# Rework of the destination-record scatter: direct unrolled indirect stores from `pay` and `pos`, four completion semaphores, and a two-phase split in place of three

A Trainium2 kernel in raw Bass, reviewed for correctness before it was run.

## The reference

~~~python
import numpy as np
import jax
import jax.numpy as jnp
def _softmax(x, axis=-1):
    return jax.nn.softmax(x, axis=axis)
def _gelu(x):
    return jax.nn.gelu(x, approximate=True)
def _silu(x):
    return jax.nn.silu(x)
def _sigmoid(x):
    return jax.nn.sigmoid(x)
def _layernorm(x, axis=-1, eps=1e-05):
    m = jnp.mean(x, axis=axis, keepdims=True)
    v = jnp.var(x, axis=axis, keepdims=True)
    return (x - m) / jnp.sqrt(v + eps)
def _scatter_add(tgt, idx, src, axis=0):
    return tgt.at[idx].add(src)
def _segment_sum(src, seg, n):
    return jax.ops.segment_sum(src, seg, n)
kernel_name = 'mk_gnn_preln_d2_gnn_r16_51bd5f'
def setup_inputs(seed: int=0):
    np.random.seed(seed)
    _w = jnp.asarray
    def _rec_inputs():
        import jax
        import jax.numpy as jnp
        _gk = jax.random.key(seed)
        x = -0.0005121 + 1.001 * jax.random.normal(jax.random.fold_in(_gk, 1), (6250, 128), jnp.float32)
        src = jax.random.randint(jax.random.fold_in(_gk, 2), (100000,), 0, 6250, jnp.int32)
        dst = jnp.minimum((6250 * jax.random.uniform(jax.random.fold_in(_gk, 3), (100000,)) ** 2.0).astype(jnp.int32), 99999)
        _o = jnp.argsort(dst, stable=True)
        src = src[_o]
        dst = dst[_o]
        return (x, src, dst)
    x, src, dst = _rec_inputs()
    def _L0_gnn_setup():
        import jax, jax.numpy as jnp
        import numpy as np
        N = 25000
        E = 25000
        D = 128
        H = 3
        NEG_SLOPE = 0.2
        BN_EPS = 1e-05
        def _gatv2(x, edge_index, Wl, bl, Wr, br, att, bias):
            n = x.shape[0]
            h, d = att.shape
            loops = jnp.arange(n)
            src = jnp.concatenate([edge_index[0], loops])
            dst = jnp.concatenate([edge_index[1], loops])
            xl = (x @ Wl + bl).reshape(n, h, d)
            xr = (x @ Wr + br).reshape(n, h, d)
            e = jax.nn.leaky_relu(xl[src] + xr[dst], NEG_SLOPE)
            score = jnp.einsum('ehd,hd->eh', e, att)
            m = jax.ops.segment_max(score, dst, num_segments=n)
            ex = jnp.exp(score - m[dst])
            denom = jax.ops.segment_sum(ex, dst, num_segments=n)
            alpha = ex / denom[dst]
            out = jax.ops.segment_sum(alpha[:, :, None] * xl[src], dst, num_segments=n)
            return out.reshape(n, h * d) + bias
        def _batchnorm(x, gamma, beta):
            mu = jnp.mean(x, axis=0)
            var = jnp.var(x, axis=0)
            return gamma * (x - mu) * jax.lax.rsqrt(var + BN_EPS) + beta
        key = jax.random.key(seed)
        ks = iter(jax.random.split(key, 32))
        s = 0.1
        p = {}
        p['x'] = jax.random.normal(next(ks), (N, D), jnp.float32)
        p['edge_index'] = jax.random.randint(next(ks), (2, E), 0, N, jnp.int64)
        for i in (1, 2):
            p[f'Wl{i}'] = s * jax.random.normal(next(ks), (D, H * D), jnp.float32)
            p[f'bl{i}'] = jnp.zeros((H * D,), jnp.float32)
            p[f'Wr{i}'] = s * jax.random.normal(next(ks), (D, H * D), jnp.float32)
            p[f'br{i}'] = jnp.zeros((H * D,), jnp.float32)
            p[f'att{i}'] = s * jax.random.normal(next(ks), (H, D), jnp.float32)
            p[f'bc{i}'] = jnp.zeros((H * D,), jnp.float32)
            p[f'g{i}'] = jnp.ones((D,), jnp.float32)
            p[f'be{i}'] = jnp.zeros((D,), jnp.float32)
        p['W1'] = s * jax.random.normal(next(ks), (H * D, D), jnp.float32)
        p['b1'] = jnp.zeros((D,), jnp.float32)
        p['W2'] = s * jax.random.normal(next(ks), (2 * H * D, D), jnp.float32)
        p['b2'] = jnp.zeros((D,), jnp.float32)
        return p
    _L0_gnn_all = _L0_gnn_setup()
    _L0_gnn_in = {k: v for k, v in _L0_gnn_all.items() if k in ('Wl1', 'bl1', 'Wr1', 'br1', 'att1', 'bc1', 'g1', 'be1', 'Wl2', 'bl2', 'Wr2', 'br2', 'att2', 'bc2', 'g2', 'be2', 'W1', 'b1', 'W2', 'b2')}
    del _L0_gnn_all
    def _L1_gnn_setup():
        import jax, jax.numpy as jnp
        import numpy as np
        N_NODES = 3125
        N_EDGES = 50000
        D_MODEL = 128
        N_HEAD = 8
        key = jax.random.key(seed)
        k1, k2, k3, k4, k5 = jax.random.split(key, 5)
        scale = 1.0 / np.sqrt(D_MODEL)
        return {'embeds': jax.random.normal(k1, (N_NODES, D_MODEL), dtype=jnp.float32), 'edge_index': jax.random.randint(k2, (2, N_EDGES), 0, N_NODES, dtype=jnp.int64), 'qTrans': jax.random.normal(k3, (D_MODEL, D_MODEL), dtype=jnp.float32) * scale, 'kTrans': jax.random.normal(k4, (D_MODEL, D_MODEL), dtype=jnp.float32) * scale, 'vTrans': jax.random.normal(k5, (D_MODEL, D_MODEL), dtype=jnp.float32) * scale, 'ln_scale': jnp.ones((D_MODEL,), dtype=jnp.float32), 'ln_bias': jnp.zeros((D_MODEL,), dtype=jnp.float32)}
    _L1_gnn_all = _L1_gnn_setup()
    _L1_gnn_in = {k: v for k, v in _L1_gnn_all.items() if k in ('qTrans', 'kTrans', 'vTrans', 'ln_scale', 'ln_bias')}
    del _L1_gnn_all
    return {'x': x, 'src': src, 'dst': dst, 'L0_gnn_Wl1': _L0_gnn_in['Wl1'], 'L0_gnn_bl1': _L0_gnn_in['bl1'], 'L0_gnn_Wr1': _L0_gnn_in['Wr1'], 'L0_gnn_br1': _L0_gnn_in['br1'], 'L0_gnn_att1': _L0_gnn_in['att1'], 'L0_gnn_bc1': _L0_gnn_in['bc1'], 'L0_gnn_g1': _L0_gnn_in['g1'], 'L0_gnn_be1': _L0_gnn_in['be1'], 'L0_gnn_Wl2': _L0_gnn_in['Wl2'], 'L0_gnn_bl2': _L0_gnn_in['bl2'], 'L0_gnn_Wr2': _L0_gnn_in['Wr2'], 'L0_gnn_br2': _L0_gnn_in['br2'], 'L0_gnn_att2': _L0_gnn_in['att2'], 'L0_gnn_bc2': _L0_gnn_in['bc2'], 'L0_gnn_g2': _L0_gnn_in['g2'], 'L0_gnn_be2': _L0_gnn_in['be2'], 'L0_gnn_W1': _L0_gnn_in['W1'], 'L0_gnn_b1': _L0_gnn_in['b1'], 'L0_gnn_W2': _L0_gnn_in['W2'], 'L0_gnn_b2': _L0_gnn_in['b2'], 'L1_gnn_qTrans': _L1_gnn_in['qTrans'], 'L1_gnn_kTrans': _L1_gnn_in['kTrans'], 'L1_gnn_vTrans': _L1_gnn_in['vTrans'], 'L1_gnn_ln_scale': _L1_gnn_in['ln_scale'], 'L1_gnn_ln_bias': _L1_gnn_in['ln_bias']}
def reference(x, src, dst, L0_gnn_Wl1, L0_gnn_bl1, L0_gnn_Wr1, L0_gnn_br1, L0_gnn_att1, L0_gnn_bc1, L0_gnn_g1, L0_gnn_be1, L0_gnn_Wl2, L0_gnn_bl2, L0_gnn_Wr2, L0_gnn_br2, L0_gnn_att2, L0_gnn_bc2, L0_gnn_g2, L0_gnn_be2, L0_gnn_W1, L0_gnn_b1, L0_gnn_W2, L0_gnn_b2, L1_gnn_qTrans, L1_gnn_kTrans, L1_gnn_vTrans, L1_gnn_ln_scale, L1_gnn_ln_bias):
    import jax
    import jax.numpy as jnp
    def _L0_gnn_ref(x, edge_index, Wl1, bl1, Wr1, br1, att1, bc1, g1, be1, Wl2, bl2, Wr2, br2, att2, bc2, g2, be2, W1, b1, W2, b2):
        import jax, jax.numpy as jnp
        import numpy as np
        N = 25000
        E = 25000
        D = 128
        H = 3
        NEG_SLOPE = 0.2
        BN_EPS = 1e-05
        def _gatv2(x, edge_index, Wl, bl, Wr, br, att, bias):
            n = x.shape[0]
            h, d = att.shape
            loops = jnp.arange(n)
            src = jnp.concatenate([edge_index[0], loops])
            dst = jnp.concatenate([edge_index[1], loops])
            xl = (x @ Wl + bl).reshape(n, h, d)
            xr = (x @ Wr + br).reshape(n, h, d)
            e = jax.nn.leaky_relu(xl[src] + xr[dst], NEG_SLOPE)
            score = jnp.einsum('ehd,hd->eh', e, att)
            m = jax.ops.segment_max(score, dst, num_segments=n)
            ex = jnp.exp(score - m[dst])
            denom = jax.ops.segment_sum(ex, dst, num_segments=n)
            alpha = ex / denom[dst]
            out = jax.ops.segment_sum(alpha[:, :, None] * xl[src], dst, num_segments=n)
            return out.reshape(n, h * d) + bias
        def _batchnorm(x, gamma, beta):
            mu = jnp.mean(x, axis=0)
            var = jnp.var(x, axis=0)
            return gamma * (x - mu) * jax.lax.rsqrt(var + BN_EPS) + beta
        x_in = _gatv2(x, edge_index, Wl1, bl1, Wr1, br1, att1, bc1)
        h = _batchnorm(x_in @ W1 + b1, g1, be1)
        h = jax.nn.relu(h)
        h2 = _gatv2(h, edge_index, Wl2, bl2, Wr2, br2, att2, bc2)
        out = jnp.concatenate([h2, x_in], axis=1) @ W2 + b2
        out = _batchnorm(out, g2, be2)
        return jax.nn.relu(out)
    def _L1_gnn_ref(embeds, edge_index, qTrans, kTrans, vTrans, ln_scale, ln_bias):
        import jax, jax.numpy as jnp
        import numpy as np
        N_NODES = 3125
        N_EDGES = 50000
        D_MODEL = 128
        N_HEAD = 8
        rows = edge_index[0]
        cols = edge_index[1]
        n, d = embeds.shape
        e = rows.shape[0]
        h = N_HEAD
        hd = d // h
        rowEmbeds = embeds[rows]
        colEmbeds = embeds[cols]
        q = (rowEmbeds @ qTrans).reshape(e, h, hd)
        k = (colEmbeds @ kTrans).reshape(e, h, hd)
        v = (colEmbeds @ vTrans).reshape(e, h, hd)
        att = jnp.einsum('ehd,ehd->eh', q, k)
        att = jnp.clip(att, -10.0, 10.0)
        expAtt = jnp.exp(att)
        attNorm = jax.ops.segment_sum(expAtt, rows, num_segments=n)[rows]
        att = expAtt / (attNorm + 1e-08)
        resEdges = (att[:, :, None] * v).reshape(e, d)
        res = jax.ops.segment_sum(resEdges, rows, num_segments=n)
        res = res + embeds
        mu = jnp.mean(res, axis=-1, keepdims=True)
        var = jnp.var(res, axis=-1, keepdims=True)
        out = (res - mu) * jax.lax.rsqrt(var + 1e-06) * ln_scale + ln_bias
        return out
    edge_index = jnp.stack([src, dst])
    h = jnp.maximum(_layernorm(x, axis=-1), 0.0)
    x = x + _L0_gnn_ref(h, edge_index, L0_gnn_Wl1, L0_gnn_bl1, L0_gnn_Wr1, L0_gnn_br1, L0_gnn_att1, L0_gnn_bc1, L0_gnn_g1, L0_gnn_be1, L0_gnn_Wl2, L0_gnn_bl2, L0_gnn_Wr2, L0_gnn_br2, L0_gnn_att2, L0_gnn_bc2, L0_gnn_g2, L0_gnn_be2, L0_gnn_W1, L0_gnn_b1, L0_gnn_W2, L0_gnn_b2)
    h = jnp.maximum(_layernorm(x, axis=-1), 0.0)
    x = x + _L1_gnn_ref(h, edge_index, L1_gnn_qTrans, L1_gnn_kTrans, L1_gnn_vTrans, L1_gnn_ln_scale, L1_gnn_ln_bias)
    return x
_drawn_inputs = setup_inputs
def setup_inputs(seed=0):
    import zlib
    import numpy as np
    out = dict(_drawn_inputs(seed))
    spreads = {'L0_gnn_bl1': (0.0, 0.39),
     'L0_gnn_br1': (0.0, 0.342),
     'L0_gnn_bc1': (0.0, 0.8),
     'L0_gnn_g1': (1.0, 0.2),
     'L0_gnn_be1': (0.0, 0.1),
     'L0_gnn_bl2': (0.0, 0.581),
     'L0_gnn_br2': (0.0, 0.531),
     'L0_gnn_bc2': (0.0, 0.8),
     'L0_gnn_g2': (1.0, 0.2),
     'L0_gnn_be2': (0.0, 0.1),
     'L0_gnn_b1': (0.0, 0.8),
     'L0_gnn_b2': (0.0, 0.8),
     'L1_gnn_ln_scale': (1.0, 0.2),
     'L1_gnn_ln_bias': (0.0, 0.1)}
    factors = {}
    for name, (base, spread) in spreads.items():
        noise = np.random.default_rng([zlib.crc32(name.encode()), seed]).standard_normal(out[name].shape)
        drawn = base * np.exp(spread * noise) if base else spread * noise
        out[name] = jnp.asarray(drawn.astype(out[name].dtype))
    for name, factor in factors.items():
        out[name] = (out[name] * factor).astype(out[name].dtype)
    return out
~~~

## The kernel before

This version passed the check below.

Parts that the change does not touch are left out, as marked.

~~~python
from contextlib import ExitStack
import concourse.bass as bass
from concourse import mybir
F32 = mybir.dt.float32
BF16 = mybir.dt.bfloat16
I32 = mybir.dt.int32
ALU = mybir.AluOpType
ACT = mybir.ActivationFunctionType
AX_X = mybir.AxisListType.X
PE, DVE = mybir.EngineType.PE, mybir.EngineType.DVE
ds = bass.ds
P = 128
N, D = 6250, 128
E = 100000
H = 3
HD = H * D
DW = D + 2
HE = H * DW
NB = -(-N // P)
NPAD = NB * P
TAIL = N - (NB - 1) * P
EC = 125
COLS = E // EC
CU = 8
RROWS = COLS // CU
TURNS = COLS // CU // 2
RANK_TURNS = TURNS * 41 // 50
NORM_TURNS = TURNS * 45 // 50
PAD_KEY = 16384
SLOTROW = 1024
TG = SLOTROW // P
TILES = P * TG
SLOTS = TILES * P
G = 4
GS = 2
GROUPS = -(-((E + N + NB * (GS * P - 1)) // (GS * P)) // 16) * 16
T_DST = GROUPS * GS
CT = 16
CG = CT // GS
CROW = CT + 1
CR = H * CROW
SPARE = NB * HE
T_SRC = -(-((E + NB * (P - 1)) // P) // (2 * G)) * 2 * G
assert max(T_DST, T_SRC) <= TILES and GROUPS <= 512
BLOCK_BITS = 6
assert NB <= 1 << BLOCK_BITS and G * BLOCK_BITS <= 24 and TILES % G == 0
LH = 8
KV = 2 * D
VW = D + LH
BIG = 3.0e38
SLOPE = 0.2
NODE_W = max((NB + 1) * HE, 2 * NPAD + NB * VW)
WORK_W = 14200
class Order:
    def __init__(self, eng, sem):
        self.eng, self.sem, self.n = eng, sem, 0
    def __call__(self, ins):
        ins.then_inc(self.sem, 1)
        self.n += 1
        self.eng.wait_ge(self.sem, self.n)
        return self.n
def later(g, n=1):
    return not isinstance(g, int) or g >= n
def reused(j):
    return later(j)
def snapped(eng, value):
    return value if isinstance(value, int) else eng.snap(value)
def pipeline(eng, groups, stages, unroll=2, number=False):
    ahead, behind = max(lead for lead, _ in stages), min(lead for lead, _ in stages)
    def at(turn, s):
        numbers = {}
        for lead, fn in stages:
            q = s + lead
            if isinstance(turn, int) and not 0 <= unroll * turn + q < groups:
                continue
            if not number:
                fn(turn + q // unroll, q % unroll)
                continue
            if q not in numbers:
                numbers[q] = snapped(eng, unroll * turn + q)
            fn(turn + q // unroll, q % unroll, numbers[q])
    first = -(-(unroll - behind) // unroll)
    last = (groups - ahead) // unroll
    for t in range(-ahead, unroll * first):
        at(t // unroll, t % unroll)
    with eng.Fori(first, last) as i:
        for s in range(unroll):
            at(i, s)
    for t in range(unroll * last, groups - behind):
        at(t // unroll, t % unroll)
class Carver:
    def __init__(self, area):
        self.area, self.at = area, 0
# ... lines 94 to 98 left out
class Core:
    def __init__(self, nc, ctx):
        self.nc, self.ctx = nc, ctx
        def sb(name, shape, dt):
            return ctx.enter_context(nc.sbuf_tensor(name, shape, dt))
# ... lines 104 to 118 left out
        self.lower = sb("lower", [P, P], F32)
        self.pay = sb("pay", [EC, COLS, 2], I32)
        self.pos_s = sb("pos_s", [EC, COLS], I32)
        self.gather_col = sb("gather_col", [P, TILES], I32)
        self.lo_col = sb("lo_col", [P, TILES], F32)
        self.block_row = sb("block_row", [1, TILES // G], I32)
        self.from_col = sb("from_col", [1, GROUPS], I32)
        self.into_col = sb("into_col", [1, GROUPS], I32)
        self.stays = sb("stays", [P, GROUPS], F32)
        self.psum = ctx.enter_context(nc.psum_tensor("bank", [P, 8 * 512], F32))
        self.bank = [self.psum[:, i * 512:(i + 1) * 512] for i in range(8)]
        def dram(name, shape, dt):
            return nc.dram_tensor(name, shape, dt, kind="Internal").ap()
# ... lines 132 to 142 left out
    def sem(self, name):
        s = self.nc.alloc_semaphore(name)
        self.passing.append(s)
        return s
    def gather_sem(self, name):
        return self.ctx.enter_context(self.nc.semaphore(name))
    def recycle(self):
# ... lines 150 to 154 left out
        for s in self.passing:
            self.nc.release_semaphore(s)
        self.passing = []
def constants(k, io):
# ... lines 159 to 164 left out
    with nc.Block() as block:
        @block.gpsimd
        def _(pool):
            nc.gpsimd.iota(row_i, pattern=[[1, P]], base=0, channel_multiplier=0).then_inc(made, 1)
            nc.gpsimd.iota(part_i, pattern=[[1, 1]], base=0, channel_multiplier=1).then_inc(made, 1)
            nc.gpsimd.iota(tile_i, pattern=[[1, TG]], base=0, channel_multiplier=TG).then_inc(made, 1)
            nc.gpsimd.iota(k.node_i[:, :], pattern=[[P, NB]], base=0, channel_multiplier=1).then_inc(made, 1)
        @block.vector
        def _(dve):
# ... lines 174 to 190 left out
        def _(sp):
            sp.wait_ge(filled, 2)
            for rec, fill in ((k.rec_d, fill_d), (k.rec_s, fill_s)):
                sp.dma_start(rec.rearrange("(p s) f -> p (s f)", p=P), fill).then_inc(stored, 16)
            sp.wait_ge(stored, 32)
def sort_by_dst(k, io, beside):
# ... lines 197 to 212 left out
    HALF = CU // 2
# ... lines 214 to 274 left out
    HU = 8
# ... lines 276 to 332 left out
    with nc.Block() as block:
        @block.sync
        def _(sp):
            def load_keys(j, s):
                h = 2 * j + s
                if reused(j):
                    sp.wait_ge(peered, h - 1)
                at = h * (HALF * EC)
# ... lines 341 to 345 left out
        def _(act):
            def copy_table(j, s):
# ... lines 348 to 352 left out
                if later(c, 2):
                    act.wait_ge(looked, c - 1)
                nc.scalar.copy(table[s], run).then_inc(copied, 1)
            pipeline(act, COLS, [(0, copy_table)])
            beside.on_scalar(act)
        @block.tensor
        def _(pe):
            nc.tensor.matmul(run, k.ident[:, :], table0, start=True, stop=True).then_inc(inited, 1)
            pe.wait_ge(inited, 1)
            def look_up(j, s):
                h = 2 * j + s
                pe.wait_ge(ohT_ready, h + 1)
                for u in range(HALF):
# ... lines 366 to 369 left out
                    nc.tensor.matmul(run, oh_lo[s][:, u, :], oh_hi[s][:, u, 0:NB], start=False, stop=True,
                                     skip_group_check=True).then_inc(updated, 1)
                    nc.tensor.matmul(look[u], oh_loT[s][:, u * EC:(u + 1) * EC], table[u % 2],
                                     start=True, stop=True).then_inc(looked, 1)
            pipeline(pe, halves, [(0, look_up)])
            beside.on_tensor(pe)
        @block.vector
        def _(dve):
# ... lines 378 to 383 left out
            def one_hots(j, s):
                h = 2 * j + s
                if reused(j):
                    dve.wait_ge(updated, HALF * h - HALF)
                    dve.wait_ge(summed, HALF * h - HALF)
                one_hot_rows(oh_lo[s], lo, ahead[0], P)
                one_hot_rows(oh_hi[s], hi, ahead[0], NB)
            def key_columns(j, s):
                h = 2 * j + s
                if reused(j):
                    dve.wait_ge(looked, HALF * h - HALF)
                dve.wait_ge(bc_ready[s], 32 * j + 32)
                nc.vector.tensor_scalar(oh_loT[s], lo_bc[s], k.part_f[:, 0:1], None, ALU.is_equal).then_inc(ohT_ready, 1)
            def count_peers(j, s):
                h = 2 * j + s
                if reused(j):
                    dve.wait_ge(ranked, h - 1)
                for u in range(HALF):
                    c = ahead[u]
                    last = nc.vector.scalar_tensor_tensor(out=junk_e[s][u], in0=key_bc[s][0:EC, u * EC:(u + 1) * EC],
                                                          scalar=key["dst"][:, ds(c, 1)], in1=k.lower[0:EC, 0:EC],
                                                          op0=ALU.is_equal, op1=ALU.mult, accum_out=peers[s][:, u:u + 1])
                last.then_inc(peered, 1)
            def read_table(u):
                def fn(j, s):
                    h = 2 * j + s
                    if u == 0 and later(h):
                        dve.wait_ge(summed, here[0])
                    if u == 0 and later(h, 2):
                        dve.wait_ge(ranked, h - 1)
                    dve.wait_ge(looked, here[u + 1])
                    nc.vector.scalar_tensor_tensor(out=junk_m[u], in0=look[u], scalar=1.0, in1=oh_hi[s][:, u, 0:NB],
                                                   op0=ALU.mult, op1=ALU.mult, accum_out=before[s][:, u:u + 1]
                                                   ).then_inc(summed, 1)
                return fn
            def slots(j, s):
                h = 2 * j + s
                dve.wait_ge(summed, here[HALF])
                dve.wait_ge(peered, h + 1)
                nc.vector.tensor_tensor(pos_d[:, ds(here[0], HALF)], before[s], peers[s], ALU.add).then_inc(ranked, 1)
            pipeline(dve, halves, [(1, columns_of(ahead)), (0, columns_of(here)), (1, one_hots), (0, read_table(0)),
                                   (0, read_table(1)), (1, key_columns), (0, read_table(2)), (0, read_table(3)),
                                   (1, count_peers), (0, slots)])
            beside.on_vector(dve)
        @block.gpsimd
        def _(pool):
            for b in range(NB):
                n = P if b < NB - 1 else TAIL
                pool.indirect_dma_start(k.rec_d, bass.IndirectOffsetOnAxis(ap=self_pos[0:n, b:b + 1], axis=0),
                                        self_rec[0:n, b, :], None).then_inc(scattered, 16)
            records.write(pool, 0, RANK_TURNS, ranked)
            pool.wait_ge(scattered, 16 * NB)
    return records
class Records:
    def __init__(self, k):
        self.k = k
        self.pos = k.gather_col[0:EC, 0:COLS]
        cut = Carver(k.lo_col)
        self.slot = [cut(CU, I32, EC) for _ in range(2)]
        self.rec = [cut(2 * CU, I32, EC).rearrange("p (u f) -> p u f", f=2) for _ in range(2)]
        self.written = [k.gather_sem(f"r_written{s}") for s in range(2)]
        self.staged = k.sem("r_staged")
    def write(self, pool, first, last, ranked=None):
        def turn(j):
            for s in range(2):
                if ranked is not None:
                    pool.wait_ge(ranked, 4 * j + 2 * s + 2)
                    pool.nop(nofuse=True)
                scatter_columns(self.k, pool, self.pos, self.k.rec_d, self.rec[s], self.slot[s], self.staged,
                                self.written[s], j, s)
        if first == 0:
            turn(0)
        with pool.Fori(max(first, 1), last) as i:
            turn(i)
        if last == TURNS:
            for s in range(2):
                pool.wait_ge(self.written[s], 16 * CU * TURNS)
def scatter_columns(k, pool, pos, table, rec, slot, staged, written, j, s, n=CU, first=0):
    nc = k.nc
    step = 2 * j + s
    if reused(j):
        pool.wait_ge(written, 16 * n * j)
        pool.nop(nofuse=True)
    nc.gpsimd.tensor_copy(rec, k.pay[:, ds(step * n + first, n), :]).then_inc(staged, 1)
    nc.gpsimd.tensor_copy(slot, pos[:, ds(step * n + first, n)]).then_inc(staged, 1)
    pool.wait_ge(staged, 2 * step + 2)
    pool.nop(nofuse=True)
    for u in range(n):
        pool.indirect_dma_start(table, bass.IndirectOffsetOnAxis(ap=slot[:, u:u + 1], axis=0),
                                rec[:, u, :], None).then_inc(written, 16)
def block_tiles(k, do, total, tot_i, tiles_f, tend, tbase, blk_f, blk_i, junk, whole=1):
    nc = k.nc
    do(nc.vector.tensor_scalar(tot_i, total, float(whole * P - 1), None, ALU.add))
    do(nc.vector.tensor_scalar(tot_i, tot_i, 6 + whole, None, ALU.logical_shift_right))
    do(nc.vector.tensor_copy(tiles_f, tot_i))
    if whole > 1:
        do(nc.vector.tensor_scalar(tiles_f, tiles_f, float(whole), None, ALU.mult))
    do(nc.vector.tensor_tensor_scan(tend, k.ones[:, 0:NB], tiles_f, 0.0, ALU.mult, ALU.add))
    do(nc.vector.tensor_tensor(tbase, tend, tiles_f, ALU.subtract))
    for g in range(TG):
        do(nc.vector.tensor_scalar(junk, tend, k.tile_f[:, g:g + 1], None, ALU.is_le, ALU.add,
                                   accum_out=blk_f[:, g:g + 1]))
    do(nc.vector.tensor_scalar(blk_f, blk_f, float(NB - 1), None, ALU.min))
class SortBySrc:
    def __init__(self, k):
        self.k = k
        cut = Carver(k.feat)
        self.key_i, self.hi = cut(COLS, I32, EC), cut(COLS, F32, EC)
        self.away = [cut(COLS, F32, EC) for _ in range(2)]
        self.oh = [cut(COLS, F32, EC) for _ in range(2)]
        self.rank = cut(COLS, F32, EC)
        self.term = [cut(COLS, F32, EC) for _ in range(2)]
        self.lane, self.first = cut(NB, F32, EC), cut(NB, F32, EC)
        self.tot_i, self.tiles_f, self.tend, self.tbase = cut(NB, I32), cut(NB), cut(NB), cut(NB)
        self.blk_f, self.blk_i, self.junk = cut(TG), cut(TG, I32), cut(NB)
        names = ("order", "away", "counted", "summed", "blk", "stored", "based", "oh", "term", "kept")
        (self.order, self.away_ready, self.counted, self.summed, self.blk_ready, self.stored, self.based, self.oh_ready,
         self.term_ready, self.kept) = (k.sem(f"s_{n}") for n in names)
        self.halves = [slice(0, COLS // 2), slice(COLS // 2, COLS)]
        self.total = [k.bank[0][0:EC, 0:COLS // 2], k.bank[1][0:EC, 0:COLS // 2]]
    def key_blocks(self, do, src_key):
        nc = self.k.nc
        do(nc.vector.tensor_copy(self.key_i, src_key))
        do(nc.vector.tensor_scalar(self.key_i, self.key_i, 7, None, ALU.logical_shift_right))
        do(nc.vector.tensor_copy(self.hi, self.key_i))
    def one_hot(self, act, n, b, out, **sums):
# ... lines 510 to 526 left out
    def on_vector(self, dve):
# ... lines 528 to 532 left out
        nc.vector.tensor_copy(self.blk_i, self.blk_f).then_inc(self.blk_ready, 1)
        do(nc.vector.scalar_tensor_tensor(out=self.first, in0=self.tbase[0:EC, :], scalar=float(P),
                                          in1=k.bank[2][0:EC, NB:2 * NB], op0=ALU.mult, op1=ALU.add))
        do(nc.vector.tensor_scalar(self.first, self.first, -1.0, None, ALU.add))
        for b in range(NB):
            oh = self.oh[b % 2]
            dve.wait_ge(self.oh_ready, b + 1)
            do(nc.vector.tensor_tensor_scan(rank, oh, oh, self.first[:, b:b + 1], ALU.add, ALU.bypass))
            if b >= 2:
                dve.wait_ge(self.kept, b - 1)
# ... lines 543 to 559 left out
    def on_sync(self, sp):
# ... lines 561 to 563 left out
        sp.wait_ge(self.stored, 16)
def slot_tables(k, rec, block_dram, gathered, key, ends, tag, sums=None):
    nc = k.nc
    cut = Carver(k.wide)
    raw = cut(2 * SLOTROW, I32)
    pair = raw.rearrange("p (s f) -> p s f", f=2)
# ... lines 570 to 584 left out
    with nc.Block() as block:
# ... lines 586 to 590 left out
        def _(sp):
            sp.dma_start(raw, rec.rearrange("(p s) f -> p (s f)", p=P)).then_inc(loaded, 16)
            sp.dma_start(block_i, block_dram.rearrange("(o t) -> o t", o=1)).then_inc(loaded, 16)
            if ends:
# ... lines 595 to 608 left out
        def _(dve):
# ... lines 610 to 657 left out
            else:
# ... lines 659 to 663 left out
                do(nc.vector.tensor_copy(k.block_row[:, :], word))
            for n, col in enumerate((k.gather_col, k.lo_col)):
                for half, (g0, g1) in enumerate(((0, 4), (4, TG))):
                    dve.wait_ge(turned, 2 * n + half + 1)
# ... lines 668 to 689 left out
def key_rows(k, out, tile, n):
    shape = [P, n, P]
    return k.nc.vector.tensor_tensor(out.rearrange("p (u m) -> p u m", u=n), k.iota_f[:, :].unsqueeze(1).to_broadcast(shape),
                                     k.lo_col[:, ds(tile, n)].unsqueeze(2).to_broadcast(shape), ALU.is_equal)
def load_nodes(sp, x, area, loaded):
    whole = (NB - 1) * P
    sp.dma_start(area[:, 0:(NB - 1) * D].rearrange("p (b d) -> p b d", d=D),
                 x[0:whole, :].rearrange("(b p) d -> p b d", p=P)).then_inc(loaded, 16)
    sp.dma_start(area[0:TAIL, (NB - 1) * D:NB * D], x[whole:N, :]).then_inc(loaded, 16)
def center(k, do, dve, x, xc, square, mean, rstd, eps, sq_ready, squared, var_ready, rooted):
    nc = k.nc
    x3 = x.rearrange("p (b d) -> p b d", d=D)
    xc3 = xc.rearrange("p (b d) -> p b d", d=D)
    do(nc.vector.tensor_reduce(mean, x3, AX_X, ALU.add))
    do(nc.vector.tensor_scalar(mean, mean, 1.0 / D, None, ALU.mult))
    nc.vector.tensor_tensor(xc3, x3, mean.unsqueeze(2).to_broadcast([P, NB, D]), ALU.subtract).then_inc(sq_ready, 1)
    dve.wait_ge(squared, 1)
    do(nc.vector.tensor_reduce(rstd, square.rearrange("p (b d) -> p b d", d=D), AX_X, ALU.add))
    nc.vector.tensor_scalar(rstd, rstd, 1.0 / D, eps, ALU.mult, ALU.add).then_inc(var_ready, 1)
    dve.wait_ge(rooted, 1)
    do(nc.vector.reciprocal(rstd, rstd))
def scale_rows(k, rows, by):
    rows3 = rows.rearrange("p (b d) -> p b d", d=D)
    return k.nc.vector.tensor_tensor(rows3, rows3, by.unsqueeze(2).to_broadcast([P, NB, D]), ALU.mult)
def norm_to_features(k, x, rows, scratch, load, tag, records=None):
    nc = k.nc
    cut = Carver(k.work)
    mean, rstd = cut(NB), cut(NB)
    stage = [cut(P) for _ in range(2)]
    names = ("loaded", "order", "sq_ready", "squared", "var", "rooted", "ready", "cleared")
    loaded, order, sq_ready, squared, var_ready, rooted, ready, cleared = (k.sem(f"n{tag}_{n}") for n in names)
    staged = [k.sem(f"n{tag}_staged{s}") for s in range(2)]
    turned = [k.sem(f"n{tag}_turned{s}") for s in range(2)]
    kept = [k.sem(f"n{tag}_kept{s}") for s in range(2)]
    with nc.Block() as block:
        if records is not None:
            @block.gpsimd
            def _(pool):
                records.write(pool, RANK_TURNS, NORM_TURNS)
        if load is not None:
            @block.sync
            def _(sp):
                sp.wait_ge(cleared, 1)
                load_nodes(sp, load, x, loaded)
        @block.scalar
        def _(act):
            act.wait_ge(sq_ready, 1)
            nc.scalar.activation(scratch, rows, ACT.Square).then_inc(squared, 1)
            act.wait_ge(var_ready, 1)
            nc.scalar.activation(rstd, rstd, ACT.Sqrt).then_inc(rooted, 1)
            act.wait_ge(ready, 1)
            def relu(j, s):
                if reused(j):
                    act.wait_ge(turned[s], j)
                nc.scalar.activation(stage[s], rows[:, ds((2 * j + s) * P, P)], ACT.Relu).then_inc(staged[s], 1)
            pipeline(act, NB, [(0, relu)])
        @block.tensor
        def _(pe):
            def turn(j, s):
                pe.wait_ge(staged[s], j + 1)
                if reused(j):
                    pe.wait_ge(kept[s], j)
                nc.tensor.transpose(k.bank[s][:, 0:P], stage[s], k.ident[:, :]).then_inc(turned[s], 1)
            pipeline(pe, NB, [(0, turn)])
        @block.vector
        def _(dve):
            do = Order(dve, order)
            if load is not None:
                nc.vector.memset(x[:, (NB - 1) * D:NB * D], 0.0).then_inc(cleared, 1)
                dve.wait_ge(loaded, 32)
            center(k, do, dve, x, rows, scratch, mean, rstd, 1e-5, sq_ready, squared, var_ready, rooted)
            scale_rows(k, rows, rstd).then_inc(ready, 1)
            def keep(j, s):
                dve.wait_ge(turned[s], j + 1)
                nc.vector.tensor_copy(k.hT[:, ds((2 * j + s) * P, P)], k.bank[s][:, 0:P]).then_inc(kept[s], 1)
            pipeline(dve, NB, [(0, keep)])
            do(nc.vector.tensor_scalar(rows, rows, 0.0, None, ALU.max)) if load is None else None
def by_head(v):
    return v.rearrange("p (h w) -> p h w", h=H)
def node_tables(k, gathered_w, local_ws, gather_w, local_w, table, local, bias_rows, att, tag,
                records=None):
    nc = k.nc
    cut = Carver(k.work)
    w = cut(gather_w + local_w)
    bias = [cut(local_w) for _ in bias_rows]
    stage = [cut(P) for _ in range(2)]
    out = [cut(gather_w) for _ in range(2)]
    att_bc = cut(HD) if att is not None else None
    loaded, order, weights_set = k.sem(f"w{tag}_loaded"), k.sem(f"w{tag}_order"), k.sem(f"w{tag}_weights")
    names = ("staged", "done", "copied", "kept", "stored")
    staged, done, copied, kept, stored = ([k.sem(f"w{tag}_{n}{s}") for s in range(2)] for n in names)
    table3 = table.rearrange("(b p) d -> b p d", p=P)
    n_loads = len(gathered_w) + len(local_ws) + len(bias_rows) + (att is not None)
    with nc.Block() as block:
        @block.sync
        def _(sp):
            for at, group in ((0, gathered_w), (gather_w, local_ws)):
                for v in group:
                    if att is None:
                        sp.dma_start(w[:, at:at + v.shape[1]], v).then_inc(loaded, 16)
                    else:
                        sp.dma_start(by_head(w[:, at:at + HE])[:, :, 0:D], v.rearrange("p (h d) -> p h d", h=H)
                                     ).then_inc(loaded, 16)
                    at += v.shape[1]
            for b, v in zip(bias, bias_rows):
                sp.dma_start(by_head(b)[:, :, 0:D], v.partition_broadcast(P).rearrange("p (h d) -> p h d", h=H)
                             ).then_inc(loaded, 16)
            if att is not None:
                sp.dma_start(att_bc, att.rearrange("h d -> (h d)").partition_broadcast(P)).then_inc(loaded, 16)
            def store(j, s):
                sp.wait_ge(copied[s], j + 1)
                sp.dma_start(table3[ds(2 * j + s, 1), :, :].rearrange("o p d -> (o p) d"), out[s]).then_inc(stored[s], 16)
            pipeline(sp, NB, [(0, store)])
            for s in range(2):
                sp.wait_ge(stored[s], 16 * ((NB + 1 - s) // 2))
        if records is not None:
            @block.gpsimd
            def _(pool):
                records.write(pool, NORM_TURNS, TURNS)
        @block.tensor
        def _(pe):
            pe.wait_ge(weights_set, 1)
            def products(j, s):
                pe.wait_ge(staged[s], j + 1)
                if reused(j):
                    pe.wait_ge(copied[s], j)
                    pe.wait_ge(kept[s], j)
                nc.tensor.matmul(k.bank[s][:, 0:gather_w], stage[s], w[:, 0:gather_w], start=True, stop=True)
                nc.tensor.matmul(k.bank[2 + s][:, 0:local_w], stage[s], w[:, gather_w:gather_w + local_w],
                                 start=True, stop=True).then_inc(done[s], 1)
            pipeline(pe, NB, [(0, products)])
        @block.scalar
        def _(act):
            def take(j, s):
                if reused(j):
                    act.wait_ge(done[s], j)
                nc.scalar.copy(stage[s], k.hT[:, ds((2 * j + s) * P, P)]).then_inc(staged[s], 1)
            def copy(j, s):
                act.wait_ge(done[s], j + 1)
                if reused(j):
                    act.wait_ge(stored[s], 16 * j)
                nc.scalar.copy(out[s], k.bank[s][:, 0:gather_w]).then_inc(copied[s], 1)
            pipeline(act, NB, [(1, take), (0, copy)])
        @block.vector
        def _(dve):
            do = Order(dve, order)
            dve.wait_ge(loaded, 16 * n_loads)
            if bias_rows:
                do(nc.vector.tensor_tensor(by_head(bias[0])[:, :, 0:D], by_head(bias[0])[:, :, 0:D],
                                           by_head(bias[1])[:, :, 0:D], ALU.add))
            if att is not None:
                by_att = out[0][:, 0:HD].rearrange("p (h d) -> p h d", h=H)
                for v in (by_head(w[:, 0:HE]), by_head(w[:, HE:2 * HE]), by_head(bias[0])):
                    do(nc.vector.tensor_tensor(by_att, v[:, :, 0:D], att_bc.rearrange("p (h d) -> p h d", h=H), ALU.mult))
                    do(nc.vector.tensor_reduce(v[:, :, D], by_att, AX_X, ALU.add))
# ... lines 845 to 854 left out
def gat_edges(k, att, half, tag):
    nc = k.nc
    groups, U = GROUPS, 2 * CG
    V = 4
    W = GS * HE
    cut = Carver(k.wide)
    ring = cut(U * W)
    ring4 = ring.rearrange("p (t h w) -> p t h w", h=H, w=DW)
# ... lines 863 to 866 left out
    index = [cut(CT, I32) for _ in range(2)]
    rec = [cut(2 * CU, I32, EC).rearrange("p (u f) -> p u f", f=2) for _ in range(2)]
    slot = [cut(CU, I32, EC) for _ in range(2)]
    att_w = cut(HE)
    score = [cut(CR) for _ in range(2)]
# ... lines 872 to 875 left out
    drop, fade = cut(H, F32, 1), cut(H, F32, 1)
    first = [cut(1) for _ in range(2)]
    fade_col = [cut(H) for _ in range(2)]
    pair = [k.psum[:, s * 1024:(s + 1) * 1024].rearrange("p (u c) -> p u c", u=GS) for s in range(2)]
# ... lines 880 to 885 left out
    by_chunk = lambda v: v.rearrange("o (h t) -> o h t", t=CROW)
    gathered = [k.gather_sem(f"a{tag}_gathered{s}") for s in range(U)]
    written = [k.gather_sem(f"a{tag}_written{s}") for s in range(2)]
    index_set, lo_ready, gate_set = ([k.sem(f"a{tag}_{n}{s}") for s in range(2)] for n in ("index", "lo", "gate"))
    names = ("loaded", "order", "preset", "staged", "picked", "looked", "added", "weighed", "reduced", "placed", "weighted",
             "byvec", "summed", "acced", "fixed")
    (loaded, order, preset, staged, picked, looked, added, weighed, reduced, placed, weighted, byvec, summed, acced,
     fixed) = (k.sem(f"a{tag}_{n}") for n in names)
    names = ("turned", "scanned", "endsT", "seq", "carried", "carryT", "m1", "dropped", "m2", "shifted", "exped", "back",
             "weights", "faded", "lane", "dimmed")
    (turned, scanned, endsT, seq_set, carried, carryT, m1_set, dropped, m2_set, shifted, exped, back, weights, faded,
     lane_set, dimmed) = (k.sem(f"a{tag}_{n}") for n in names)
    cols = COLS // 2
    scatter_turns = cols // U
    def chunk(j, s):
        return 2 * j + s // CG
    with nc.Block() as block:
        @block.gpsimd
        def _(pool):
            def gather(j, s):
# ... lines 906 to 916 left out
            def stage(j, n):
                step = 2 * j + n
                c = half * cols + step * CU
                if reused(j):
                    pool.wait_ge(written[n], 16 * CU * j)
                    pool.nop(nofuse=True)
                nc.gpsimd.tensor_copy(rec[n], k.pay[:, ds(c, CU), :]).then_inc(staged, 1)
                nc.gpsimd.tensor_copy(slot[n], k.pos_s[:, ds(c, CU)]).then_inc(staged, 1)
                pool.wait_ge(staged, 2 * step + 2)
                pool.nop(nofuse=True)
            def scatter(n, u):
                pool.indirect_dma_start(k.rec_s, bass.IndirectOffsetOnAxis(ap=slot[n][:, u:u + 1], axis=0),
                                        rec[n][:, u, :], None).then_inc(written[n], 16)
            def both(j):
                for s in range(U):
# ... lines 932 to 941 left out
            for n in range(2):
                pool.wait_ge(written[n], 16 * CU * scatter_turns)
        @block.sync
        def _(sp):
# ... lines 946 to 981 left out
        def _(pe):
# ... lines 983 to 996 left out
            def sums(j, s):
# ... lines 998 to 1007 left out
                last.then_inc(summed, 1)
            def turn(j, s):
                if s % CG != CG - 1:
                    return
# ... lines 1012 to 1078 left out
        def _(dve):
# ... lines 1080 to 1103 left out
            def first_lane(j, s):
                if s % CG:
                    return
                dve.wait_ge(picked, CG * j + s // 2 + 1)
                nc.vector.tensor_copy(first[s // CG], pick[s // 2 % 2][:, 0:1]).then_inc(lane_set, 1)
            def add(j, s):
                g = U * j + s
# ... lines 1111 to 1117 left out
            def weigh(j, s):
# ... lines 1119 to 1121 left out
                nc.vector.scalar_tensor_tensor(out=zu, in0=zu, scalar=0.0, in1=att_w.unsqueeze(1).to_broadcast([P, GS, HE]),
                                               op0=ALU.max, op1=ALU.mult).then_inc(weighed, 1)
            def places(j, s):
                g = U * j + s
# ... lines 1126 to 1160 left out
            def scans(j, s):
# ... lines 1162 to 1167 left out
                nc.vector.tensor_tensor_scan(bwd[:, ::-1], gate[n][:, 2 * P:3 * P][:, ::-1], rows_in[:, ::-1], -BIG, ALU.add,
                                             ALU.max).then_inc(scanned, 1)
            def sequence(j, s):
                if s % CG != CG - 1:
# ... lines 1172 to 1179 left out
            def carry(j, s):
# ... lines 1181 to 1185 left out
                nc.vector.tensor_tensor_scan(cbwd[:, 0:CR][:, ::-1], rowgate[n][:, CR:2 * CR][:, ::-1], ends_in[1][:, ::-1],
                                             -BIG, ALU.add, ALU.max).then_inc(carried, 1)
            def spread_fwd(j, s):
                if s % CG != CG - 1:
# ... lines 1190 to 1196 left out
                nc.vector.scalar_tensor_tensor(out=peak, in0=gate[n][:, P:2 * P], scalar=init_in[0], in1=local,
                                               op0=ALU.add, op1=ALU.max).then_inc(m1_set, 1)
            def spread_bwd(j, s):
                if s % CG != CG - 1:
# ... lines 1201 to 1205 left out
                nc.vector.scalar_tensor_tensor(out=peak, in0=gate[n][:, 3 * P:4 * P], scalar=init_in[1], in1=peak,
                                               op0=ALU.add, op1=ALU.max).then_inc(m2_set, 1)
            def shift_rows(j, s):
                if s % CG != CG - 1:
# ... lines 1210 to 1215 left out
            def spread_weights(j, s):
# ... lines 1217 to 1222 left out
                dve.wait_ge(lane_set, c + 1)
                nc.vector.tensor_scalar(fade_col[n], fade_in, -1.0, first[n], ALU.add, ALU.mult).then_inc(dimmed, 1)
                dve.wait_ge(dimmed, c + 1)
                nc.vector.tensor_scalar(fade_col[n], fade_col[n], 1.0, k.stays[:, ds(chunk(j, s) * CG, 1)], ALU.add, ALU.mult
# ... lines 1227 to 1234 left out
def node_layer(k, row_biases, mats, outs, tag):
    nc = k.nc
    cut = Carver(k.work)
    M = len(mats)
# ... lines 1239 to 1249 left out
    with nc.Block() as block:
# ... lines 1251 to 1259 left out
        def _(pe):
            pe.wait_ge(loaded, 16 * n_loads)
            def turn(j, s):
                pe.wait_ge(rows_set[s], j + 1)
                if reused(j):
# ... lines 1265 to 1317 left out
def batch_norm(k, y, gamma, beta, scale, shift, tag):
    nc = k.nc
    cut = Carver(k.work[:, 0:400])
    CH = 250
# ... lines 1322 to 1324 left out
    with nc.Block() as block:
# ... lines 1326 to 1333 left out
        def _(dve):
# ... lines 1335 to 1345 left out
            do(nc.vector.tensor_tensor(shift, cols[:, 1:2], shift, ALU.subtract))
def gat_layer(k, io, n, records=None):
    w = {m: io[f"L0_gnn_{m}{n}"] for m in ("Wl", "Wr", "bl", "br", "att")}
    node_tables(k, (w["Wl"],), (w["Wr"],), HE, HE, k.xl, k.node, (w["bl"], w["br"]), w["att"], f"{n}",
# ... lines 1350 to 1362 left out
def residual_rows(k, io, scale, shift):
# ... lines 1364 to 1369 left out
    with nc.Block() as block:
# ... lines 1371 to 1375 left out
        def _(act):
            def relu(j, s):
                if reused(j):
                    act.wait_ge(turned[s], j)
                nc.scalar.activation(stage[s], k.y2[:, ds((2 * j + s) * P, P)], ACT.Relu, bias=shift,
                                     scale=scale).then_inc(staged[s], 1)
            pipeline(act, NB, [(0, relu)])
        @block.tensor
        def _(pe):
            def turn(j, s):
                pe.wait_ge(staged[s], j + 1)
                if reused(j):
                    pe.wait_ge(kept[s], j)
# ... lines 1389 to 1399 left out
def edge_attention(k, q_area, acc):
    nc = k.nc
    groups = T_SRC // G
    U = 4
# ... lines 1404 to 1417 left out
    with nc.Block() as block:
        @block.gpsimd
        def _(pool):
            def gather(j, s):
# ... lines 1422 to 1426 left out
                for u in range(G):
                    pool.indirect_dma_start(kv[s][:, u * KV:(u + 1) * KV], None, k.kv,
                                            bass.IndirectOffsetOnAxis(ap=index[s][:, u:u + 1], axis=0)).then_inc(gathered[s], 16)
            pipeline(pool, groups, [(0, gather)], U)
        @block.sync
# ... lines 1432 to 1474 left out
        def _(dve):
# ... lines 1476 to 1495 left out
            def clip(j, s, g):
                dve.wait_ge(att_set, g + 1)
                nc.vector.tensor_scalar(att[s % 2], att[s % 2], -10.0, 10.0, ALU.max, ALU.min).then_inc(clipped, 1)
            def places(j, s, g):
                first = snapped(dve, g * G)
                if later(g, 2):
                    dve.wait_ge(summed, first - G)
                key_rows(k, place[s % 2], first, G)
            def weigh(j, s, g):
# ... lines 1505 to 1568 left out
def program(nc, io):
    with ExitStack() as ctx:
        k = Core(nc, ctx)
        g = {n: io[f"L0_gnn_{n}"] for n in ("bl1", "bc1", "g1", "be1", "bl2", "bc2", "g2", "be2", "W1", "b1", "W2", "b2")}
        scale = ctx.enter_context(nc.sbuf_tensor("bn_scale", [P, 1], F32))
        shift = ctx.enter_context(nc.sbuf_tensor("bn_shift", [P, 1], F32))
# ... lines 1575 to 1594 left out
_INS = ["x", "src", "dst"] + [f"L0_gnn_{n}" for n in (
    "Wl1", "bl1", "Wr1", "br1", "att1", "bc1", "g1", "be1", "Wl2", "bl2", "Wr2", "br2", "att2", "bc2", "g2", "be2",
    "W1", "b1", "W2", "b2")] + [f"L1_gnn_{n}" for n in ("qTrans", "kTrans", "vTrans", "ln_scale", "ln_bias")]
def kernel(**inputs):
# ... lines 1599 to 1603 left out
    for name in _INS:
        a = np.ascontiguousarray(inputs[name])
        arrays[f"in_{name}"] = a
        io[name] = nc.dram_tensor(f"in_{name}", a.shape, mybir.dt.from_np(a.dtype), kind="ExternalInput").ap()
    io["out"] = nc.dram_tensor("out_0", (N, D), F32, kind="ExternalOutput").ap()
# ... lines 1609 to 1612 left out
~~~

## The change

The destination-sort records are scattered to `rec_d` straight from `k.pay` and the rank table, with no copy into staging tiles in `lo_col`. The loop over 800 columns is unrolled, so each indirect store takes a fixed column as data and as offsets, and two Pool copies and their wait disappear from each group of eight columns. Four semaphores, used in turn, let up to sixteen stores stay in flight. The scatter now ends inside the first normalisation phase, so `node_tables` no longer carries a share of it.

~~~diff
--- before.py
+++ after.py
@@ -22,11 +22,10 @@
 EC = 125
 COLS = E // EC
 CU = 8
 RROWS = COLS // CU
-TURNS = COLS // CU // 2
-RANK_TURNS = TURNS * 41 // 50
-NORM_TURNS = TURNS * 45 // 50
+RANK_COLS = 736
+NORM_COLS = 800
 PAD_KEY = 16384
 SLOTROW = 1024
 TG = SLOTROW // P
 TILES = P * TG
@@ -430,48 +429,31 @@
             for b in range(NB):
                 n = P if b < NB - 1 else TAIL
                 pool.indirect_dma_start(k.rec_d, bass.IndirectOffsetOnAxis(ap=self_pos[0:n, b:b + 1], axis=0),
                                         self_rec[0:n, b, :], None).then_inc(scattered, 16)
-            records.write(pool, 0, RANK_TURNS, ranked)
+            records.write(pool, 0, RANK_COLS, ranked)
             pool.wait_ge(scattered, 16 * NB)
     return records
 class Records:
     def __init__(self, k):
         self.k = k
         self.pos = k.gather_col[0:EC, 0:COLS]
-        cut = Carver(k.lo_col)
-        self.slot = [cut(CU, I32, EC) for _ in range(2)]
-        self.rec = [cut(2 * CU, I32, EC).rearrange("p (u f) -> p u f", f=2) for _ in range(2)]
-        self.written = [k.gather_sem(f"r_written{s}") for s in range(2)]
-        self.staged = k.sem("r_staged")
+        self.written = [k.gather_sem(f"r_written{s}") for s in range(4)]
     def write(self, pool, first, last, ranked=None):
-        def turn(j):
-            for s in range(2):
-                if ranked is not None:
-                    pool.wait_ge(ranked, 4 * j + 2 * s + 2)
-                    pool.nop(nofuse=True)
-                scatter_columns(self.k, pool, self.pos, self.k.rec_d, self.rec[s], self.slot[s], self.staged,
-                                self.written[s], j, s)
-        if first == 0:
-            turn(0)
-        with pool.Fori(max(first, 1), last) as i:
-            turn(i)
-        if last == TURNS:
-            for s in range(2):
-                pool.wait_ge(self.written[s], 16 * CU * TURNS)
-def scatter_columns(k, pool, pos, table, rec, slot, staged, written, j, s, n=CU, first=0):
-    nc = k.nc
-    step = 2 * j + s
-    if reused(j):
-        pool.wait_ge(written, 16 * n * j)
-        pool.nop(nofuse=True)
-    nc.gpsimd.tensor_copy(rec, k.pay[:, ds(step * n + first, n), :]).then_inc(staged, 1)
-    nc.gpsimd.tensor_copy(slot, pos[:, ds(step * n + first, n)]).then_inc(staged, 1)
-    pool.wait_ge(staged, 2 * step + 2)
-    pool.nop(nofuse=True)
-    for u in range(n):
-        pool.indirect_dma_start(table, bass.IndirectOffsetOnAxis(ap=slot[:, u:u + 1], axis=0),
-                                rec[:, u, :], None).then_inc(written, 16)
+        k = self.k
+        for c in range(first, last):
+            n, turn = c % 4, c // 4
+            if ranked is not None and (n == 0 or c == first):
+                pool.wait_ge(ranked, turn + 1)
+                pool.nop(nofuse=True)
+            if turn >= 4:
+                pool.wait_ge(self.written[n], 16 * (turn - 3))
+                pool.nop(nofuse=True)
+            pool.indirect_dma_start(k.rec_d, bass.IndirectOffsetOnAxis(ap=self.pos[:, c:c + 1], axis=0),
+                                    k.pay[:, c, :], None).then_inc(self.written[n], 16)
+        if last == COLS:
+            for n in range(4):
+                pool.wait_ge(self.written[n], 16 * (COLS // 4))
 def block_tiles(k, do, total, tot_i, tiles_f, tend, tbase, blk_f, blk_i, junk, whole=1):
     nc = k.nc
     do(nc.vector.tensor_scalar(tot_i, total, float(whole * P - 1), None, ALU.add))
     do(nc.vector.tensor_scalar(tot_i, tot_i, 6 + whole, None, ALU.logical_shift_right))
@@ -724,9 +706,9 @@
     with nc.Block() as block:
         if records is not None:
             @block.gpsimd
             def _(pool):
-                records.write(pool, RANK_TURNS, NORM_TURNS)
+                records.write(pool, RANK_COLS, NORM_COLS)
         if load is not None:
             @block.sync
             def _(sp):
                 sp.wait_ge(cleared, 1)
@@ -801,12 +783,8 @@
                 sp.dma_start(table3[ds(2 * j + s, 1), :, :].rearrange("o p d -> (o p) d"), out[s]).then_inc(stored[s], 16)
             pipeline(sp, NB, [(0, store)])
             for s in range(2):
                 sp.wait_ge(stored[s], 16 * ((NB + 1 - s) // 2))
-        if records is not None:
-            @block.gpsimd
-            def _(pool):
-                records.write(pool, NORM_TURNS, TURNS)
         @block.tensor
         def _(pe):
             pe.wait_ge(weights_set, 1)
             def products(j, s):
~~~

## The check

The check is the build for the chip, then a run in the instruction-level simulator with its race detector on. The run must end, and the outputs must be finite and agree with the reference within bounds. The ways it can end:

A. it passes
B. a data race: two accesses to the same memory (SBUF, PSUM or DRAM) that nothing orders, a PSUM bank conflict among them
C. a semaphore race: a wait that different increments can meet, or an increment or clear that is not ordered with a wait and can change what the wait sees
D. deadlock or hang: instructions wait on each other for ever, whether the build finds the cycle, the simulator stops, or the run times out
E. NaN or inf turns up in an output or on the way
F. wrong values: finite, but they differ from the reference by more than the check allows
G. a read of memory that was never written or still holds another tile's data, or an access out of bounds
H. the build refuses the kernel: no space, an operand or instruction that the hardware rules do not allow, or a check of the builder such as low-precision accumulation
I. the chip stops the program with an error

## The review, before the run

**Column and phase counts.** `COLS` is 100000 / 125 = 800. The sort phase writes columns 0 to 735 and the norm phase writes 736 to 799, since `NORM_COLS = 800`. The second call therefore meets `last == COLS`, and every column is written exactly once. Each of the four semaphores receives 200 stores, and the closing wait `16 * (COLS // 4)` = 3200 is the full count. `rec_d` is complete at the end of the norm block, earlier than before, so the later read in `slot_tables` is ordered. Dropping the `node_tables` share loses nothing.

**Ranks before use.** `slots` on the Vector engine increments `ranked` once per half of four columns. Column c belongs to half c // 4, and the wait is `ranked >= turn + 1` at `n == 0`. Columns 4t to 4t+3 are therefore written before they are read. The largest wait is 184 of 200 increments. In the norm phase the ranks come from an earlier block. Safe.

**Source buffers.** The stores now read `k.pay[:, c, :]` and `self.pos[:, c:c + 1]` asynchronously. The Vector engine may still be writing later columns of `pos`, which are disjoint bytes. The old code read both arrays through the norm phase and into `node_tables`, so nothing may overwrite them there. `slot_tables` rewrites `gather_col` only after the full wait. Safe.

**Shapes and dtypes.** The data is [125, 2] int32 and the offsets are [125, 1] int32, the same forms as the old `rec[:, u, :]` and `slot[:, u:u + 1]`. The column index is a Python integer, so no register offset is involved. Safe.

**DRAM writes.** Record slots are distinct, and the old code also kept many unordered scatters in flight. Unchanged in kind.

**Removed names and resources.** In the code shown, `scatter_columns`, `TURNS`, `RANK_TURNS` and `NORM_TURNS` have no remaining users. `gat_edges` has its own `stage` and `scatter`. The change adds two lasting semaphores and drops `r_staged`.

**The throttle wait.** This deserves the least trust:

`if turn >= 4: pool.wait_ge(self.written[n], 16 * (turn - 3))`

At column 16, n = 0 and turn = 4. Four stores have been issued on `written[0]`, for columns 0, 4, 8 and 12, worth 64 increments. The wait asks for 16. No earlier wait on that semaphore has confirmed any of the four.

The 16 can come from column 0, from column 12, or from a mixture of partial completions. In general t stores are issued and t − 3 are awaited, so three unawaited stores can always feed the threshold. The Trainium skill's page "DMA: Bandwidth & Descriptors" states that a DMA's 16 increments come from engines finishing independently. It also says that two DMAs in flight on one semaphore can satisfy a wait meant for the earlier one, and it advises one semaphore per in-flight slot.

The old scatter kept that rule. Its wait `16 * n * j` came when exactly n·j stores had been issued on that semaphore, so only full completion could meet it. The other DMA waits visible here follow the same discipline: `bc_ready[s]` at 32j + 32, `stored[s]` at 16j, and a separate `gathered` semaphore for each of the 16 ring slots. The new wait departs from it.

The wait protects no buffer, since sources are never reused and the final wait is full. The values should therefore be right. The hazard is the semaphore itself: a detector that does not treat one Pool queue as finishing in order has an ambiguous wait at column 16. If it grants FIFO completion per queue, the version passes. Sixteen semaphores with full-count waits, or `16 * turn` on the existing four, would close the question.

**Numerics.** The stored data and ranks do not change.

Chances: A 29%, B 5%, C 58%, D 2%, E 0.5%, F 1.5%, G 1%, H 2.5%, I 0.5%.

Forecast: C.

## The result

The version failed with a semaphore race.

~~~text
SemaphoreRace: Pool (I-2058) waits for semaphore $114 r_written0 >= 16, which can be met by Pool (I-2003) (incremented it to 16) and also by Pool (I-2045) (incremented it to 64): on hardware the wait may pass after either.
~~~

## The repair

A later version passed the same check. Against the failing version:

~~~diff
--- before.py
+++ after.py
@@ -17,18 +17,19 @@
 DW = D + 2
 HE = H * DW
 NB = -(-N // P)
 NPAD = NB * P
 TAIL = N - (NB - 1) * P
 EC = 125
 COLS = E // EC
 CU = 8
 RROWS = COLS // CU
+DEEP = 16
 RANK_COLS = 736
 NORM_COLS = 800
 PAD_KEY = 16384
 SLOTROW = 1024
 TG = SLOTROW // P
 TILES = P * TG
 SLOTS = TILES * P
 G = 4
 GS = 2
@@ -431,34 +432,34 @@
                 pool.indirect_dma_start(k.rec_d, bass.IndirectOffsetOnAxis(ap=self_pos[0:n, b:b + 1], axis=0),
                                         self_rec[0:n, b, :], None).then_inc(scattered, 16)
             records.write(pool, 0, RANK_COLS, ranked)
             pool.wait_ge(scattered, 16 * NB)
     return records
 class Records:
     def __init__(self, k):
         self.k = k
         self.pos = k.gather_col[0:EC, 0:COLS]
-        self.written = [k.gather_sem(f"r_written{s}") for s in range(4)]
+        self.written = [k.gather_sem(f"r_written{s}") for s in range(DEEP)]
     def write(self, pool, first, last, ranked=None):
         k = self.k
         for c in range(first, last):
-            n, turn = c % 4, c // 4
-            if ranked is not None and (n == 0 or c == first):
-                pool.wait_ge(ranked, turn + 1)
+            n, turn = c % DEEP, c // DEEP
+            if ranked is not None and (c % 4 == 0 or c == first):
+                pool.wait_ge(ranked, c // 4 + 1)
                 pool.nop(nofuse=True)
-            if turn >= 4:
-                pool.wait_ge(self.written[n], 16 * (turn - 3))
+            if turn:
+                pool.wait_ge(self.written[n], 16 * turn)
                 pool.nop(nofuse=True)
             pool.indirect_dma_start(k.rec_d, bass.IndirectOffsetOnAxis(ap=self.pos[:, c:c + 1], axis=0),
                                     k.pay[:, c, :], None).then_inc(self.written[n], 16)
         if last == COLS:
-            for n in range(4):
-                pool.wait_ge(self.written[n], 16 * (COLS // 4))
+            for n in range(DEEP):
+                pool.wait_ge(self.written[n], 16 * (COLS // DEEP))
 def block_tiles(k, do, total, tot_i, tiles_f, tend, tbase, blk_f, blk_i, junk, whole=1):
     nc = k.nc
     do(nc.vector.tensor_scalar(tot_i, total, float(whole * P - 1), None, ALU.add))
     do(nc.vector.tensor_scalar(tot_i, tot_i, 6 + whole, None, ALU.logical_shift_right))
     do(nc.vector.tensor_copy(tiles_f, tot_i))
     if whole > 1:
         do(nc.vector.tensor_scalar(tiles_f, tiles_f, float(whole), None, ALU.mult))
     do(nc.vector.tensor_tensor_scan(tend, k.ones[:, 0:NB], tiles_f, 0.0, ALU.mult, ALU.add))
     do(nc.vector.tensor_tensor(tbase, tend, tiles_f, ALU.subtract))
~~~

## Which parts matter

Each of these was run through the same check:

- only the part of the repair at lines 26 to 26 (from `RANK_COLS = 736`) of the failing version: failed with a semaphore race, as before
- the repair without its part at lines 440 to 440 (from `self.written = [k.gather_sem(f"r_written{s}") for s in range(4)]`) of the failing version: was refused by the build ("IndexError: list index out of range /   line 1555, in program: records = sort_by_dst(k, io, SortBySrc(k)) /   line 428, in sort_by_dst: @block.gpsimd")
- the repair without its part at lines 444 to 449 (from `n, turn = c % 4, c // 4`) of the failing version: failed with a semaphore race, as before
- the repair without its part at lines 454 to 455 (from `for n in range(4):`) of the failing version: deadlocked ("DeadlockException: Deadlock detected! / simulate(): machine quiescent with 5 timeline(s) still parked — deadlock: /   core 0 I-6357: parked on SemWait { wait: SyncWait { sync_type: semaphore, id: 114, ant_name: Some("r_written0"), wait_mode: sem_ge_imm, wait_value: Some(3200), wait_reg: None }, receive_overhead_ns: 8 }")

## Why

The fault is the throttle in `Records.write`: `n, turn = c % 4, c // 4`, then `if turn >= 4:` and `pool.wait_ge(self.written[n], 16 * (turn - 3))`. Each semaphore is meant to carry up to four unfinished stores, and the wait names a count that one store's worth of increments reaches.

Only one wait in the loop asks `written[0]` for 16, the one at column 16, where n = 0 and turn = 4. Pool has by then issued four stores on that semaphore, for columns 0, 4, 8 and 12. They take it to 16, 32, 48 and 64 in code order.

So the increment "to 16" in the message is column 0's store and the increment "to 64" is column 12's. No earlier wait on `r_written0` separates them. As the review says, a store's 16 increments come from engines that finish independently, so the count of 16 does not say whether one store, or parts of several, made it up. That is the tool's "on hardware the wait may pass after either".

The pattern recurs. At every column from 16 on, `turn` stores have been issued and `turn - 3` are awaited. The tool reports only the first.

The repair gives each store in flight its own semaphore. With `n, turn = c % DEEP, c // DEEP` and `DEEP = 16`, column 16 has n = 0 and turn = 1, and its wait is `16 * turn` = 16. Only column 0's store has been issued on that semaphore. In general exactly `turn` stores precede the wait and all of them are awaited. This removes the ambiguity rather than hiding it, and the depth of sixteen is kept.

The runs show how the parts depend on each other:

- `DEEP = 16` alone changes nothing, because no other line uses it. The race stays.
- Without the block at lines 444 to 449 the sixteen semaphores exist, but `c % 4` still uses four of them with the old threshold. The race stays. This block is the cure.
- Without the longer list, `written[n]` runs off a list of four and the build stops with `IndexError`.
- Without the new closing loop, the old one waits for 16 * (800 // 4) = 3200. `r_written0` now gets only 50 stores, or 800, so Pool parks for ever on the printed `wait_value: Some(3200)`.

The `ranked` lines inside the cured block have no part in the race. They change because `turn` now means c // 16, while ranks still arrive per four columns. `c // 4 + 1` is the old threshold.

The runs do not split that block further. A smaller change, `if turn:` with `16 * turn` on the four existing semaphores, would also await every issued store. It would allow four stores in flight instead of sixteen (not run). Whether any throttle is needed here is not settled either.

## On a chip

Wrong data is unlikely on a chip: by the code shown the wait protects no buffer, since `k.pay` and `pos` are read in place and the closing wait asks for the full 3200. The early pass itself can happen, because the Trainium skill's page "DMA: Bandwidth & Descriptors" says that increments of several DMAs in flight on one semaphore can together meet a wait meant for the earlier one. The wait would then bound the stores in flight less tightly than it reads; whether that does harm is not shown.

## The review in hindsight

The review was right. The deciding step was counting issued stores against awaited ones at column 16: "Four stores have been issued on `written[0]`, for columns 0, 4, 8 and 12, worth 64 increments. The wait asks for 16." The tool reported the same semaphore and the same 16 and 64. Comparing with the old `16 * n * j`, which came when exactly n·j stores had been issued, showed that the change broke a rule the kernel had kept.

It also separated the harmless side, that no buffer hangs on the wait, from the semaphore hazard, and so chose C over wrong values or a data race. Its first suggestion, sixteen semaphores with full-count waits, is the repair that passed; its second, `16 * turn` on four, is not run.

It left 29% for a pass, and named as the way to it a detector that "grants FIFO completion per queue". The rule the review cited, that the engines finish independently, is about the chip and does not say how the detector counts; the message shows that it grants no such order here.

## What to carry to other kernels

When a change keeps more DMAs in flight, compare, for each semaphore, the count a wait asks for with all increments that can be issued before it passes. If the wait asks for less than the whole, later DMAs may help to meet it, even where it guards no buffer. The Trainium skill's page "DMA: Bandwidth & Descriptors" gives a remedy, one semaphore per slot in flight. When the number of semaphores changes, change the list, the index, every threshold on those semaphores and the closing wait together: leaving out one part here kept the race, broke the build or deadlocked.
